# A change to a kernel

A Trainium2 kernel in raw Bass. Each change is traced through the code before it is run; then its result is given, and at the end why.

## The inputs

From the reference program:

~~~python
kernel_name = 'mk_conv_seq_d2_conv_nchw256_r4_4a30dc'
~~~

The reference program's inputs, by name, type and shape:

~~~text
x: float32 [8, 64, 32, 32]
L0_conv_ln1_scale: float32 [64]
L0_conv_ln1_bias: float32 [64]
L0_conv_w_qkv: float32 [64, 192]
L0_conv_b_qkv: float32 [192]
L0_conv_w_proj: float32 [64, 64]
L0_conv_b_proj: float32 [64]
L0_conv_rel_bias_table: float32 [225, 8]
L0_conv_ln2_scale: float32 [64]
L0_conv_ln2_bias: float32 [64]
L0_conv_w_mlp1: float32 [64, 256]
L0_conv_b_mlp1: float32 [256]
L0_conv_w_mlp2: float32 [256, 64]
L0_conv_b_mlp2: float32 [64]
L1_conv_pw1_w: float32 [64, 64]
L1_conv_pw1_b: float32 [64]
L1_conv_fc1_w: float32 [128, 64]
L1_conv_fc1_b: float32 [128]
L1_conv_fc2_w: float32 [64, 128]
L1_conv_fc2_b: float32 [64]
L1_conv_off_w: float32 [6, 64]
L1_conv_off_b: float32 [6]
L1_conv_dw3: float32 [64, 1, 3, 3]
L1_conv_dw5: float32 [64, 1, 5, 5]
L1_conv_dw7: float32 [64, 1, 7, 7]
L1_conv_pw_w: float32 [64, 192]
L1_conv_pw_b: float32 [64]
~~~

## The kernel

This version passes the check below. Parts that the changes do not touch are left out, as marked.

~~~python
import numpy as np
import concourse.bass as bass
from concourse import mybir
from contextlib import ExitStack
B, C, H, W = 8, 64, 32, 32
WS, NH, HD = 8, 8, 8
NB4 = B // 2
PIX = H * W
COLS = NB4 * PIX
G = 512
NG = COLS // G
NW = G // (WS * WS)
T = WS * WS
HIDDEN = 4 * C
KS = C // 2
KERNELS = (3, 5, 7)
TAP = 7
PAD = TAP // 2
PATCH = WS * (2 * WS - 1)
PW = W + 2 * PAD
PIMG = PW * (H + 2 * PAD)
SHIFTS = 128 // KS
NKT = (TAP + 1) // SHIFTS * TAP
SIMG = PW * (PIMG // PW - (SHIFTS - 1))
NTAP = NKT * 2
GATES = ((0, NB4 // 2), (NB4 // 2, NB4 // 2))
EPS1 = 1e-5
SCALE = float(HD) ** -0.5
# ... lines 29 to 41 left out
_CONST = {
# ... lines 43 to 60 left out
NCONST = _n
_WEIGHTS = {"vec": 16, "proj_w": 128, "mlp2_w": 2 * C, "pw1_w": 128, "fc1_w": 2 * C, "fc2_w": C, "off_w": 6,
            "off_bias": 6, "fc2_bias": C, "fuse_w": 3 * C, "taps": 3 * NTAP}
_RAW = {"qkv": 3 * 128, "proj": 128, "mlp1": HIDDEN}
def _columns(sizes):
    at, n = {}, 0
    for name, size in sizes.items():
        at[name] = (n, n + size)
        n += size
    return at, n
_WAT, NWEIGHT = _columns(_WEIGHTS)
_RAT, NRAW = _columns(_RAW)
NFIRST = _AT["average"][1]
def _constants():
    return np.ascontiguousarray(np.concatenate([np.asarray(v, np.float32) for v in _CONST.values()], axis=1))
def conv_seq_kernel(nc, d, out):
    F32, F32R = mybir.dt.float32, mybir.dt.float32r
    ALU, ACT, AX = mybir.AluOpType, mybir.ActivationFunctionType, mybir.AxisListType
    ctx = ExitStack()
    with ctx:
        attention_memory = ExitStack()
        def sb(name, shape, dt=F32, stack=ctx):
            return stack.enter_context(nc.sbuf_tensor(name, shape, dt))
        def sem(name):
            return ctx.enter_context(nc.semaphore(name))
        consts = sb("consts", [128, NCONST])
        center_average = sb("center_average", [128, 2, 128], F32R)
        def const(name):
            a, b = _AT[name]
            return consts[:, a:b]
# ... lines 91 to 94 left out
        def weight(name):
            a, b = _WAT[name]
            return weights[:, a:b]
# ... lines 98 to 107 left out
        q_bias = sb("q_bias", [128, 1])
# ... lines 109 to 115 left out
        square2, logvar2 = square_logvar2[:, 0, :], square_logvar2[:, 1, :]
# ... lines 117 to 119 left out
        h_sum = sb("h_sum", [128, NG])
        r_sum = sb("r_sum", [128, NG])
        gaps = sb("gaps", [128, 2, B])
        ones8 = sb("ones8", [B, 128])
        def at(name, shape, dt=F32):
            return sb(name, shape, dt, attention_memory)
        q_heads = at("q_heads", [128, 2, NW, NH, T])
        k_blocks = at("k_blocks", [128, 2, NW, 128])
        k_heads = at("k_heads", [128, NW, NH, T], F32R)
        q_blocks = at("q_blocks", [128, NW, 128], F32R)
        pick = at("pick", [128, NW, 128], F32R)
        minus_max = at("minus_max", [128, NH, T], F32R)
        rel = at("rel", [128, 2, NH * T], F32R)
        reverse = at("reverse", [128, 128], F32R)
        probs = at("probs", [128, NW, NH * T])
        v_blocks = at("v_blocks", [128, 2, NW * NH * 32])
        q, k, normed, rstd = (at(n, [128, G]) for n in ("q", "k", "normed", "rstd"))
        attended, projected, rstd2 = (at(n, [128, G]) for n in ("attended", "projected", "rstd2"))
        inv_sum = at("inv_sum", [128, 4 * T])
        parts = at("parts", [128, 2, G], F32R)
        normed2 = at("normed2", [128, 2, COLS], F32R)
        raw = probs[:].rearrange("p w n -> p (w n)")[:, 0:NRAW]
        qkv_raw, proj_raw, mlp1_raw = (raw[:, a:b] for a, b in _RAT.values())
        qkv_raw = qkv_raw.rearrange("p (i o) -> p i o", i=3)
# ... lines 144 to 158 left out
        def gate_memory(space, nb):
            n, a0, out = 2 * nb, 0, {}
            for name, shape in (("off_products", (n, 6)), ("greater", (n, C)), ("equal", (n, C)), ("diag", (n, C)),
                                ("score_rep", (SHIFTS, KS)), ("live", (3, n, NTAP)), ("score_row", (C,)), ("offset", (n, 6)),
                                ("gain", (n, 6)), ("shift", (n, 6)), ("pooled", (2, nb)), ("fc1_out", (n,)), ("score_col", (n,)), ("rank", (n,))):
                size = int(np.prod(shape))
                dims = " ".join("abc"[:len(shape)])
                out[name] = space[:, a0:a0 + size].rearrange(f"p ({dims}) -> p {dims}", **dict(zip("abc", shape)))
                a0 += size
            return out
        gates = (gate_memory(gate0_memory[:], GATES[0][1]), gate_memory(x1[:], GATES[1][1]))
        psum = ctx.enter_context(nc.psum_tensor("psum", [128, 8, 512], F32))
        NORM, MISC0, MISC1, MAX0, PROB0, PV = 0, 1, 2, 3, 5, 7
        S = {n: sem(n) for n in (
            "zeroed", "eps_set", "center_in", "consts_in", "x_first", "x_rest", "qkv_in", "raw_in", "weights_in", "rel_in",
            "pe_qkv_bias", "dv_qkv_bias", "qkv_ready", "pe_biases", "weights_ready", "dv_rel_high", "rel_ready", "dv_center", "dv_scaled", "dv_high",
            "x_high", "ac_x1", "po_pick", "x_low", "square_low", "x1_low", "square2_low", "dv_whole2", "dv_high2",
            "pe_xc", "pe_var", "pe_q", "pe_k", "pe_v", "pe_max", "pe_maxt", "pe_scores", "pe_pv", "pe_proj", "pe_xc2", "pe_var2",
            "ac_sq", "ac_log", "ac_rstd", "ac_q", "ac_k", "ac_v", "ac_probs", "ac_proj", "ac_sq2", "ac_log2", "ac_rstd2",
            "dv_normed", "dv_qb", "dv_kh", "dv_kb", "po_qh", "dv_max", "dv_maxt", "dv_minus", "dv_inv", "dv_att", "dv_x1", "dv_normed2",
            "pe_mlp1", "pe_mlp2", "pe_pw1", "ac_gelu", "ac_mlp", "ac_relu", "dv_x2", "dv_hsum", "dv_rsum",
            "po_images",
            "gate_dve", "gate_pe", "gate_act", "po_product", "dv_product", "dv_whole", "ac_high", "ac_first_high", "first_low_weights",
            "low_weights",
            "shift_in0", "shift_in1", "pe_conv", "dv_result", "out_done")}
        HIDDEN0, MLP, PW1, GATE, CONV0 = 3, 1, (7, 2), 0, 3
        def x_view(g, s):
            base = g * G + s * (G // 2)
            return x[:, bass.ds(base, G // 2)].rearrange("p (a w b) -> p w a b", a=WS, b=WS)
        def stripe(t, s):
            return t[:, s * (G // 2):(s + 1) * (G // 2)].rearrange("p (w a b) -> p w a b", a=WS, b=WS)
        def image_rows(part, n, b4, half):
            img = images[:, part, bass.ds(b4, 1), :].rearrange("p b (y x) -> p (b y) x", x=PW)
            return img[:, PAD + half * 16:PAD + half * 16 + 16, PAD:PAD + W]
        def taps_window(w, m):
            o = (TAP - KERNELS[m]) // 2
            w = w.rearrange("p (h x) (r o) -> p h (x r) o", h=NKT // TAP, r=2)
            return w[:, :, 2 * o:2 * (TAP - o), :]
        def factors(b4, bh, m):
            o = (TAP - KERNELS[m]) // 2
            shape = [128, NKT // TAP, 2 * KERNELS[m], C]
            tap = tap_w[:, m, bass.ds(2 * b4 + bh, 1), :]
            tap = tap.rearrange("p b (h x) -> p (b h) x", h=NKT // TAP)[:, :, 2 * o:2 * (TAP - o)]
            return tap.unsqueeze(3).to_broadcast(shape), fuse_w[:, m, :].unsqueeze(1).unsqueeze(1).to_broadcast(shape)
        GATE_STEPS, GATE_PE, GATE_ACT = 19, 3, 4
        def max_banks(n):
            return (MAX0, MAX0 + 1, MISC0) + ((PROB0, PROB0 + 1) if isinstance(n, int) and n == 0 else ())
        def low_part(engine, whole, high, low):
            return engine.tensor_tensor(low, whole, high.bitcast(F32), ALU.subtract)
        def low_of_x(engine, n):
            for s in range(2):
                ins = low_part(engine, x_view(n, s), stripe(parts[:, 0, :], s), stripe(parts[:, 1, :], s))
            ins.then_inc(S["x_low"], 1)
        def low_of_x1(engine, c):
            engine.wait_ge(S["ac_x1"], c + 1)
            low_part(engine, x1[:, bass.ds(c * G, G)], parts[:, 0, :], parts[:, 1, :]).then_inc(S["x1_low"], 1)
        def low_of_square2(engine, c):
            engine.wait_ge(S["ac_sq2"], c + 1)
            low_part(engine, square2, parts[:, 0, :], parts[:, 1, :]).then_inc(S["square2_low"], 1)
        def low_of_square(engine):
            low_part(engine, square, parts[:, 0, :], parts[:, 1, :]).then_inc(S["square_low"], 1)
        block = ctx.enter_context(nc.Block())
        @block.sync
        def _(sp):
            def load_x(b4, columns, done):
                for bh in range(2):
                    sp.dma_start(x[bh * C:(bh + 1) * C, b4 * PIX + columns.start:b4 * PIX + columns.stop],
                                 d["x"][bh * NB4 + b4, :, columns]).then_inc(done, 16)
            load_x(0, slice(0, G), S["x_first"])
            sp.dma_start(consts[:, NFIRST:], d["consts"][:, NFIRST:]).then_inc(S["consts_in"], 16)
            side = 2 * WS - 1
            run = ((WS - 1) * side + WS) * NH
            for n, name in enumerate(("rel_flipped", "rel_table")):
                src = bass.AP(d[name].tensor, d[name].offset, [[side * NH, WS], [NH, WS], [1, run]])
                sp.dma_start(rel_raw[:, n, :, :].rearrange("p f h -> p (f h)")[:, 0:run], src).then_inc(S["rel_in"], 16)
            nqkv = _RAT["qkv"][1]
            sp.dma_start(raw[:, nqkv:], d["raw"][:, nqkv:]).then_inc(S["raw_in"], 16)
            load_x(0, slice(G, PIX), S["x_rest"])
            sp.dma_start(weights[:, _WAT["vec"][1]:], d["weights"][:, _WAT["vec"][1]:]).then_inc(S["weights_in"], 16)
            for b4 in range(1, NB4):
                load_x(b4, slice(0, PIX), S["x_rest"])
            def copy_images(b4, bh):
                sp.wait_ge(S["po_images"], NB4 + 2 * b4 + 2)
                for r in range(SHIFTS):
                    src = images[bh * C:bh * C + KS, :, bass.ds(b4, 1), r * PW:r * PW + SIMG].rearrange("p l b f -> p (l b) f")
                    sp.dma_start(shifted[r * KS:(r + 1) * KS, bh, :, :].bitcast(F32), src.bitcast(F32)).then_inc(S[f"shift_in{bh}"], 16)
            def store(b4, bh):
                sp.wait_ge(S["dv_result"], 2 * b4 + bh + 1)
                sp.dma_start(out[bass.ds(bh * NB4 + b4, 1), :, :].rearrange("b c f -> (b c) f"),
                             x2[bh * C:(bh + 1) * C, bass.ds(b4 * PIX, PIX)]).then_inc(S["out_done"], 16)
            copy_images(0, 0)
            copy_images(0, 1)
            with sp.Fori(0, NB4 - 1) as i:
                for bh in range(2):
                    sp.wait_ge(S["pe_conv"], 2 * i + bh + 1)
                    copy_images(i + 1, bh)
                    store(i, bh)
            for bh in range(2):
                store(NB4 - 1, bh)
            sp.wait_ge(S["out_done"], 16 * B)
        @block.gpsimd
        def _(pool):
            pool.memset(q_blocks[:].bitcast(F32), 0.0).then_inc(S["zeroed"], 1)
            for t in (v_blocks[:], k_blocks[:], gaps[:]):
                pool.memset(t, 0.0).then_inc(S["zeroed"], 1)
            pool.memset(ones8[:], 1.0).then_inc(S["zeroed"], 1)
            def q_head(n, par, s):
                if not (isinstance(n, int) and n < 2):
                    pool.wait_ge(S["pe_scores"], NW * (n - 1))
                pool.wait_ge(S["ac_q"], n + 1)
                shape = [128, NW // 2, NH, T]
                r = slice(s * NW // 2, (s + 1) * NW // 2)
                some = q[:].rearrange("p (w t) -> p w t", t=T)[:, r]
                pool.tensor_tensor(q_heads[:, par, r], some.unsqueeze(2).to_broadcast(shape),
                                   const("head_of_channel").unsqueeze(1).unsqueeze(3).to_broadcast(shape),
                                   ALU.mult).then_inc(S["po_qh"], 1)
            def step(nxt, prev, par):
                if nxt is not None:
                    pool.wait_ge(S["x_high"], nxt + 1)
                    low_of_x(pool, nxt)
                    pool.wait_ge(S["ac_sq"], nxt + 1)
                    low_of_square(pool)
                if prev is not None:
                    low_of_x1(pool, prev)
                if nxt is not None:
                    q_head(nxt, 1 - par, 0)
                if prev is not None:
                    low_of_square2(pool, prev)
                if nxt is not None:
                    q_head(nxt, 1 - par, 1)
            pool.wait_ge(S["consts_in"], 16)
            pool.tensor_tensor(pick[:], const("window_of_row").unsqueeze(2).to_broadcast([128, NW, 128]),
                               const("same_half").unsqueeze(1).to_broadcast([128, NW, 128]), ALU.mult).then_inc(S["po_pick"], 1)
            q_head(0, 0, 0)
            q_head(0, 0, 1)
            step(1, None, 0)
            with pool.Fori(0, NG // 2 - 1) as i:
                step(2 * i + 2, 2 * i, 1)
                step(2 * i + 3, 2 * i + 1, 0)
            step(None, NG - 2, 1)
            pool.wait_ge(S["pe_scores"], NW * NG)
            for b4 in range(NB4):
                for part in range(2):
                    ins = pool.memset(images[:, part, b4, :].bitcast(F32), 0.0)
                ins.then_inc(S["po_images"], 1)
            pool.wait_ge(S["pe_pv"], 2 * NG)
            pool.memset(ones, 1.0).then_inc(S["zeroed"], 1)
            def low_image(n, b4, half):
                pool.wait_ge(S["ac_relu"], n + 1)
                pool.tensor_tensor(image_rows(1, n, b4, half), relu_out[:, half, :].rearrange("p (y x) -> p y x", x=W),
                                   image_rows(0, n, b4, half).bitcast(F32), ALU.subtract).then_inc(S["po_images"], 1)
            def products(b4, bh):
                u = 2 * b4 + bh
                if u >= 2:
                    pool.wait_ge(S["low_weights"], u - 1)
                pool.tensor_tensor(taps_window(whole_w[:, bh], 2), *factors(b4, bh, 2), ALU.mult).then_inc(S["po_product"], 1)
                if u > 0:
                    pool.wait_ge(S["dv_whole"], u)
                pool.tensor_tensor(product3[:], *factors(b4, bh, 0), ALU.mult).then_inc(S["po_product"], 1)
            def low_weights(b4, bh):
                pool.wait_ge(S["ac_high"], 2 * b4 + bh + 1)
                pool.tensor_tensor(conv_w[bh][:, 1], whole_w[:, bh], conv_w[bh][:, 0].bitcast(F32), ALU.subtract
                                   ).then_inc(S["low_weights"], 1)
# ... lines 322 to 341 left out
        NBLOCKS, NZERO = 3, 6
        @block.scalar
        def _(act):
# ... lines 345 to 348 left out
            def load_tables(which):
                act.add_instruction(mybir.InstLoadActFuncSet(name=nc.get_next_instruction_name(),
                                                             engine=mybir.EngineType.Activation, act_func_set_id=which))
            LN_AND_EXP, GELU = 6, 10
            load_tables(LN_AND_EXP)
            def high_of_x(n):
                for s in range(2):
                    ins = act.copy(stripe(parts[:, 0, :], s), x_view(n, s))
                ins.then_inc(S["x_high"], 1)
            def square_of_centered(n):
                act.wait_ge(S["pe_xc"], n + 1)
                act.activation(parts[:, 0, :], psum[:, NORM, :], ACT.Square)
                act.activation(square, psum[:, NORM, :], ACT.Square).then_inc(S["ac_sq"], 1)
            def inverse_deviation(n):
                act.wait_ge(S["pe_var"], n + 1)
                act.activation(logvar, psum[:, MISC0, :], ACT.Ln, bias=eps[:, 0:1]).then_inc(S["ac_log"], 1)
                act.wait_ge(S["ac_log"], n + 1)
                act.activation(rstd[:], logvar, ACT.Exp, scale=-0.5).then_inc(S["ac_rstd"], 1)
            def evacuate_q_and_k(n):
                act.wait_ge(S["pe_q"], n + 1)
                if not (isinstance(n, int) and n == 0):
                    act.wait_ge(S["po_qh"], 2 * n)
                act.activation(q[:], psum[:, MISC0, :], ACT.Identity, bias=q_bias[:, 0:1], scale=SCALE).then_inc(S["ac_q"], 1)
                act.wait_ge(S["pe_k"], n + 1)
                act.activation(k[:], psum[:, MISC1, :], ACT.Identity, bias=qkv_bias[:, 1:2]).then_inc(S["ac_k"], 1)
            def evacuate_v(n, par):
                act.wait_ge(S["pe_v"], n + 1)
                vb = v_blocks[:, par, :].rearrange("p (w two h e) -> p w two h e", two=2, h=NH, e=32)
                vp = psum[:, MAX0 + 1, :].rearrange("p (w b h e) -> p w b h e", b=2, h=NH, e=HD)
                for odd in range(2):
                    for bh in range(2):
                        act.copy(vb[bh * C:(bh + 1) * C, :, odd, :, bh * HD:(bh + 1) * HD],
                                 vp[odd * T:(odd + 1) * T, :, bh, :, :]).then_inc(S["ac_v"], 1)
            def exponentials(g, w):
                act.wait_ge(S["pe_scores"], NW * g + w + 1)
                act.activation(probs[:, w, :], psum[:, PROB0 + w % 2, :], ACT.Exp).then_inc(S["ac_probs"], 1)
            def evacuate_projection(c):
                act.wait_ge(S["pe_proj"], c + 1)
                act.activation(projected[:], psum[:, MISC1, :], ACT.Identity, bias=proj_bias[:, 0:1]).then_inc(S["ac_proj"], 1)
            def high_of_x1(c):
                act.wait_ge(S["dv_x1"], c + 1)
                act.copy(parts[:, 0, :], x1[:, bass.ds(c * G, G)]).then_inc(S["ac_x1"], 1)
            def square_of_centered2(c):
                act.wait_ge(S["pe_xc2"], c + 1)
                act.activation(parts[:, 0, :], psum[:, NORM, :], ACT.Square)
                act.activation(square2, psum[:, NORM, :], ACT.Square).then_inc(S["ac_sq2"], 1)
            def inverse_deviation2(c):
                act.wait_ge(S["pe_var2"], c + 1)
                act.activation(logvar2, psum[:, MISC1, :], ACT.Ln, bias=eps[:, 0:1]).then_inc(S["ac_log2"], 1)
                act.wait_ge(S["ac_log2"], c + 1)
                act.activation(rstd2[:], logvar2, ACT.Exp, scale=-0.5).then_inc(S["ac_rstd2"], 1)
            def step(g, nxt, prev, par):
                if nxt is not None:
                    high_of_x(nxt)
                    square_of_centered(nxt)
                exponentials(g, 0)
                exponentials(g, 1)
                if nxt is not None:
                    inverse_deviation(nxt)
                exponentials(g, 2)
                if prev is not None:
                    evacuate_projection(prev)
                exponentials(g, 3)
                if nxt is not None:
                    evacuate_q_and_k(nxt)
                if prev is not None:
                    high_of_x1(prev)
                if nxt is not None:
                    evacuate_v(nxt, 1 - par)
                exponentials(g, 4)
                if prev is not None:
                    square_of_centered2(prev)
                exponentials(g, 5)
                exponentials(g, 6)
                if prev is not None:
                    inverse_deviation2(prev)
                exponentials(g, 7)
# ... lines 426 to 439 left out
            def gelu(n, par, blocks=range(4)):
                for m in blocks:
                    act.wait_ge(S["pe_mlp1"], 4 * n + m + 1)
                    act.activation(hidden[:, par, m, :], psum[:, HIDDEN0 + m, :], ACT.Gelu,
                                   bias=mlp1_bias[:, m % 2:m % 2 + 1]).then_inc(S["ac_gelu"], 1)
            def evacuate_mlp(n, par):
                act.wait_ge(S["pe_mlp2"], n + 1)
                act.activation(mlp_out[:, par, :], psum[:, MLP, :], ACT.Identity, bias=vec[:, 8:9]).then_inc(S["ac_mlp"], 1)
            def relu(n, b4, half):
                act.wait_ge(S["pe_pw1"], n + 1)
                act.wait_ge(S["po_images"], n + NB4 - 1)
                bank = psum[:, PW1[half], :]
                act.activation(relu_out[:, half, :], bank, ACT.Relu, bias=vec[:, 9:10])
                act.activation(image_rows(0, n, b4, half), bank.rearrange("p (y x) -> p y x", x=W), ACT.Relu,
                               bias=vec[:, 9:10]).then_inc(S["ac_relu"], 1)
            def gate(k):
                mem, n = gates[k], 2 * GATES[k][1]
                row = mem["score_row"][0:n]
                act.wait_ge(S["gate_dve"], k * GATE_STEPS + 5)
                act.activation(row, row, ACT.Sigmoid).then_inc(S["gate_act"], 1)
                act.wait_ge(S["gate_dve"], k * GATE_STEPS + 6)
                act.activation(mem["offset"], mem["offset"], ACT.Tanh).then_inc(S["gate_act"], 1)
                act.wait_ge(S["gate_act"], k * GATE_ACT + 2)
                act.activation(mem["gain"], mem["offset"], ACT.Sigmoid).then_inc(S["gate_act"], 1)
                act.activation(mem["shift"], mem["offset"], ACT.Tanh).then_inc(S["gate_act"], 1)
            def high_weights(u, bh):
                act.wait_ge(S["dv_whole"], u + 1)
                if not (isinstance(u, int) and u < 2):
                    act.wait_ge(S["pe_conv"], u - 1)
                if isinstance(u, int) and u == 0:
                    act.copy(conv_w[bh][:, 0, 0:TAP], whole_w[:, bh, 0:TAP]).then_inc(S["ac_first_high"], 1)
                    act.copy(conv_w[bh][:, 0, TAP:], whole_w[:, bh, TAP:]).then_inc(S["ac_high"], 1)
                else:
                    act.copy(conv_w[bh][:, 0], whole_w[:, bh]).then_inc(S["ac_high"], 1)
# ... lines 474 to 508 left out
        def _(pe):
            def over_channels(bank, which):
                for part in range(2):
                    ins = pe.matmul(psum[:, bank, :], center_average[:, which, :], parts[:, part, :], start=part == 0, stop=part == 1)
                return ins
            def centered(n):
                pe.wait_ge(S["x_low"], n + 1)
                over_channels(NORM, 0).then_inc(S["pe_xc"], 1)
            def variance(n, first=False):
                pe.wait_ge(S["square_low"], n + 1)
                if not first:
                    pe.wait_ge(S["dv_maxt"], n)
                over_channels(MISC0, 1).then_inc(S["pe_var"], 1)
            def qkv(n, first=False, second=False):
                pe.wait_ge(S["dv_normed"], n + 1)
                pe.matmul(psum[:, MISC0, :], qkv_w[:, 0, :], normed[:], start=True, stop=True).then_inc(S["pe_q"], 1)
                if not (first or second):
                    pe.wait_ge(S["ac_proj"], n - 1)
                pe.matmul(psum[:, MISC1, :], qkv_w[:, 1, :], normed[:], start=True, stop=True).then_inc(S["pe_k"], 1)
                if not first:
                    pe.wait_ge(S["dv_max"], NW * n)
                for m in range(4):
                    ins = pe.matmul(psum[:, MAX0 + 1, m * 128:(m + 1) * 128], normed[:, m * 128:(m + 1) * 128],
                                    qkv_w[:, 2, :], start=True, stop=True)
                ins.then_inc(S["pe_v"], 1)
            def scores_for_max(n, w):
                if w == 0:
                    pe.wait_ge(S["dv_qb"], n + 1)
                    pe.wait_ge(S["dv_kh"], n + 1)
                if w == 1:
                    pe.wait_ge(S["ac_v"], 4 * (n + 1))
                banks = max_banks(n)
                if w >= len(banks):
                    pe.wait_ge(S["dv_max"], NW * n + w + 1 - len(banks))
                bank = psum[:, banks[w % len(banks)], :]
                pe.matmul(bank, q_blocks[:, w, :], k_heads[:, w, :, :], start=True, stop=False)
                pe.matmul(bank, reverse[:], rel[:, 0, :], start=False, stop=True).then_inc(S["pe_max"], 1)
            def transpose_maxima(n):
                pe.wait_ge(S["dv_max"], NW * (n + 1))
                pe.wait_ge(S["ac_q"], n + 1)
                pe.matmul(psum[0:C, MISC0, 0:128], maxima[:], const("ident"), start=True, stop=True).then_inc(S["pe_maxt"], 1)
            def scores(g, w, par):
                if w == 0:
                    pe.wait_ge(S["dv_kb"], g + 1)
                    pe.wait_ge(S["po_qh"], 2 * g + 1)
                    pe.wait_ge(S["dv_minus"], g + 1)
                if not (isinstance(g, int) and NW * g + w < 2):
                    pe.wait_ge(S["ac_probs"], NW * g + w - 1)
                if w == NW // 2:
                    pe.wait_ge(S["po_qh"], 2 * g + 2)
                bank = psum[:, PROB0 + w % 2, :]
                pe.matmul(bank, k_blocks[:, par, w, :], q_heads[:, par, w, :, :], start=True, stop=False)
                pe.matmul(bank, reverse[:], rel[:, 1, :], start=False, stop=False)
                pe.matmul(bank, pick[:, w, :], minus_max[:, :, :], start=False, stop=True).then_inc(S["pe_scores"], 1)
            def weighted_values(g, quad, par, between=None):
                pe.wait_ge(S["ac_probs"], NW * g + 4 * quad + 4)
                if not (isinstance(g, int) and g == 0 and quad == 0):
                    pe.wait_ge(S["dv_att"], 2 * g + quad)
                for j in range(4):
                    for hh in range(2):
                        for p in range(4):
                            w, head = 4 * quad + p, 4 * hh + j
                            at = (w * NH + head) * 32 - 16 * hh
                            pe.matmul(psum[32 * p:32 * p + 32, PV, j * T:(j + 1) * T], v_blocks[:, par, at:at + 32],
                                      probs[:, w, head * T:(head + 1) * T], start=hh == 0, stop=hh == 1)
                    if between is not None:
                        between(j)
                for hh in range(2):
                    for p in range(4):
                        w = 4 * quad + p
                        a = _AT["ones_by_head_half"][0] + 32 * hh
                        ins = pe.matmul(psum[32 * p:32 * p + 32, PV, 256:512], consts[:, a:a + 32],
                                        probs[:, w, hh * 256:(hh + 1) * 256], start=hh == 0, stop=hh == 1)
                ins.then_inc(S["pe_pv"], 1)
            def projection(c):
                pe.wait_ge(S["dv_att"], 2 * (c + 1))
                pe.matmul(psum[:, MISC1, :], proj_w, attended[:], start=True, stop=True).then_inc(S["pe_proj"], 1)
            def centered2(c):
                pe.wait_ge(S["x1_low"], c + 1)
                over_channels(NORM, 0).then_inc(S["pe_xc2"], 1)
            def variance2(c):
                pe.wait_ge(S["square2_low"], c + 1)
                if not (isinstance(c, int) and c >= NG - 2):
                    pe.wait_ge(S["ac_k"], c + 3)
                else:
                    pe.wait_ge(S["ac_proj"], c + 1)
                over_channels(MISC1, 1).then_inc(S["pe_var2"], 1)
            def other_maxima(n, j):
                for w in ((6,), (7,), (), ())[j]:
                    scores_for_max(n, w)
                if j == 3:
                    transpose_maxima(n)
            def step(g, nxt, prev, par):
                if nxt is not None:
                    centered(nxt)
                scores(g, 0, par)
                scores(g, 1, par)
                if nxt is not None:
                    variance(nxt)
                scores(g, 2, par)
                if prev is not None:
                    projection(prev)
                scores(g, 3, par)
                if nxt is not None:
                    qkv(nxt, second=isinstance(nxt, int) and nxt == 1)
                scores(g, 4, par)
                weighted_values(g, 0, par)
                if prev is not None:
                    centered2(prev)
                scores(g, 5, par)
                if nxt is not None:
                    for w in range(2):
                        scores_for_max(nxt, w)
                scores(g, 6, par)
                if prev is not None:
                    variance2(prev)
                if nxt is not None:
                    for w in range(2, 4):
                        scores_for_max(nxt, w)
                scores(g, 7, par)
                if nxt is not None:
                    for w in range(4, 6):
                        scores_for_max(nxt, w)
                weighted_values(g, 1, par, None if nxt is None else lambda j: other_maxima(nxt, j))
# ... lines 633 to 678 left out
            def pointwise1(n, half):
                pe.wait_ge(S["dv_x2"], 2 * (n + 1))
                pe.matmul(psum[:, PW1[half], :], pw1_w, x2[:, bass.ds(n * G, G)], start=True, stop=True).then_inc(S["pe_pw1"], 1)
            def gate_means(k):
                mem, n = gates[k], 2 * GATES[k][1]
                pe.wait_ge(S["gate_dve"], k * GATE_STEPS + 3)
                pe.matmul(psum[:, GATE, 8:8 + 6 * n], ones, mem["off_products"].rearrange("p b t -> p (b t)"), start=True, stop=True)
                pe.matmul(psum[:, GATE, 0:n], fc1_w, gaps[:, 0, 2 * GATES[k][0]:2 * GATES[k][0] + n], start=True,
                          stop=True).then_inc(S["gate_pe"], 1)
            def gate_scores(k):
                mem, n = gates[k], 2 * GATES[k][1]
                pe.wait_ge(S["gate_dve"], k * GATE_STEPS + 4)
                pe.matmul(psum[0:n, GATE, 64:64 + C], mem["fc1_out"], fc2_w, start=True, stop=True).then_inc(S["gate_pe"], 1)
            def gate_spread(k):
                mem, n = gates[k], 2 * GATES[k][1]
                a = _AT["batch_of_row"][0]
                pe.wait_ge(S["gate_dve"], k * GATE_STEPS + 8)
                pe.matmul(psum[:, GATE, 128:128 + n * C], ones8[0:n, :], mem["diag"][0:n], start=True, stop=True)
                pe.matmul(psum[:, GATE, 0:n], mem["score_rep"][0:n], consts[0:n, a:a + n], start=True, stop=True).then_inc(S["gate_pe"], 1)
# ... lines 698 to 753 left out
        def _(dve):
# ... lines 755 to 767 left out
            dve.wait_ge(S["dv_qkv_bias"], 1)
            dve.tensor_scalar(q_bias[:], qkv_bias[:, 0:1], SCALE, None, ALU.mult).then_inc(S["qkv_ready"], 1)
            def other_weights():
                dve.wait_ge(S["raw_in"], 16)
                dve.wait_ge(S["pe_biases"], 1)
                dve.tensor_scalar(mlp1_raw, mlp1_raw, vec[:, 2:3], None, ALU.mult).then_inc(S["dv_scaled"], 1)
                dve.wait_ge(S["dv_scaled"], 1)
                dve.tensor_copy(mlp1_w[:, 0, :], mlp1_raw).then_inc(S["dv_high"], 1)
# ... lines 776 to 779 left out
            def patches(n):
                return rel_raw[:, n, :, :].rearrange("p (a b) h -> p h a b", a=WS)[:, :, :, 0:WS]
# ... lines 782 to 794 left out
            def normalise(n):
                dve.wait_ge(S["ac_rstd"], n + 1)
                dve.tensor_tensor(normed[:], psum[:, NORM, :], rstd[:], ALU.mult).then_inc(S["dv_normed"], 1)
            def q_block(n):
                dve.wait_ge(S["ac_q"], n + 1)
                for bh in range(2):
                    r = slice(bh * C, (bh + 1) * C)
                    ins = dve.tensor_copy(q_blocks[r, :, bh * T:(bh + 1) * T], q[r, :].rearrange("p (w t) -> p w t", t=T))
                ins.then_inc(S["dv_qb"], 1)
            def k_head(n):
                dve.wait_ge(S["ac_k"], n + 1)
                for h in range(NH):
                    a = _AT["head_of_channel"][0] + h
                    ins = dve.tensor_scalar(k_heads[:, :, h, :], k[:].rearrange("p (w t) -> p w t", t=T),
                                            consts[:, a:a + 1], None, ALU.mult)
                ins.then_inc(S["dv_kh"], 1)
            def k_block(n, par):
                for bh in range(2):
                    r = slice(bh * C, (bh + 1) * C)
                    ins = dve.tensor_copy(k_blocks[r, par, :, bh * T:(bh + 1) * T], k[r, :].rearrange("p (w t) -> p w t", t=T))
                ins.then_inc(S["dv_kb"], 1)
            def take_maximum(n, w):
                dve.wait_ge(S["pe_max"], NW * n + w + 1)
                dve.tensor_reduce(maxima[:, w * NH:(w + 1) * NH], psum[:, max_banks(n)[w % len(max_banks(n))], :].rearrange("p (h t) -> p h t", t=T),
                                  AX.X, ALU.max).then_inc(S["dv_max"], 1)
            def spread_maxima(n):
                dve.wait_ge(S["pe_maxt"], n + 1)
                dve.tensor_scalar(maxima_t[0:C, :], psum[0:C, MISC0, 0:T], -1.0, None, ALU.mult)
                dve.tensor_scalar(maxima_t[C:128, :], psum[0:C, MISC0, T:2 * T], -1.0, None, ALU.mult).then_inc(S["dv_maxt"], 1)
                dve.wait_ge(S["dv_maxt"], n + 1)
                dve.tensor_tensor(minus_max[:], maxima_t[:].unsqueeze(1).to_broadcast([128, NH, T]),
                                  const("head_of_row").unsqueeze(2).to_broadcast([128, NH, T]), ALU.mult).then_inc(S["dv_minus"], 1)
            def divide_by_sums(g, quad):
                dve.wait_ge(S["pe_pv"], 2 * g + quad + 1)
                dve.reciprocal(inv_sum[:], psum[:, PV, 256:512]).then_inc(S["dv_inv"], 1)
                dve.wait_ge(S["dv_inv"], 2 * g + quad + 1)
                for j in range(4):
                    for p in range(4):
                        w = 4 * quad + p
                        ins = dve.tensor_tensor(attended[32 * j:32 * j + 32, w * T:(w + 1) * T],
                                                psum[32 * p:32 * p + 32, PV, j * T:(j + 1) * T],
                                                inv_sum[32 * p:32 * p + 32, j * T:(j + 1) * T], ALU.mult)
                ins.then_inc(S["dv_att"], 1)
            def add_residual(c):
                dve.wait_ge(S["ac_proj"], c + 1)
                for s in range(2):
                    o = x1[:, bass.ds(c * G + s * 256, 256)].rearrange("p (w a b) -> p w a b", a=WS, b=WS)
                    ins = dve.tensor_tensor(o, stripe(projected, s), x_view(c, s), ALU.add)
                ins.then_inc(S["dv_x1"], 1)
            def normalise2(c):
                dve.wait_ge(S["ac_rstd2"], c + 1)
                dve.tensor_tensor(rstd2[:], psum[:, NORM, :], rstd2[:], ALU.mult).then_inc(S["dv_whole2"], 1)
            def add_mlp(n, par):
                dve.wait_ge(S["ac_mlp"], n + 1)
                for s in range(2):
                    o = x2[:, bass.ds(n * G + s * 256, 256)].rearrange("p (a w b) -> p w a b", a=WS, b=WS)
                    i1 = x1[:, bass.ds(n * G + s * 256, 256)].rearrange("p (w a b) -> p w a b", a=WS, b=WS)
                    dve.tensor_tensor(o, stripe(mlp_out[:, par, :], s), i1, ALU.add).then_inc(S["dv_x2"], 1)
            def high_of_normed2(c):
                dve.wait_ge(S["dv_whole2"], c + 1)
                for bh in range(2):
                    r = slice(bh * C, (bh + 1) * C)
                    ins = dve.tensor_copy(normed2[r, bh, bass.ds(c * G, G)], rstd2[r, :])
                ins.then_inc(S["dv_high2"], 1)
            def low_of_normed2(c, bh):
                dve.wait_ge(S["dv_high2"], c + 1)
                r, other = slice(bh * C, (bh + 1) * C), slice((1 - bh) * C, (2 - bh) * C)
                low_part(dve, rstd2[r, :], normed2[r, bh, bass.ds(c * G, G)], normed2[other, bh, bass.ds(c * G, G)]
                         ).then_inc(S["dv_normed2"], 1)
            def step(g, nxt, prev, par):
                if nxt is not None:
                    normalise(nxt)
                if prev is not None:
                    add_residual(prev)
                if nxt is not None:
                    q_block(nxt)
                    k_head(nxt)
                    k_block(nxt, 1 - par)
                divide_by_sums(g, 0)
                if nxt is not None:
                    for w in range(3):
                        take_maximum(nxt, w)
                if prev is not None:
                    normalise2(prev)
                if nxt is not None:
                    for w in range(3, NW):
                        take_maximum(nxt, w)
                    spread_maxima(nxt)
                divide_by_sums(g, 1)
                if prev is not None:
                    high_of_normed2(prev)
                    for bh in range(2):
                        low_of_normed2(prev, bh)
            dve.wait_ge(S["ac_sq"], 1)
            low_of_square(dve)
            split_bias()
            normalise(0)
            other_weights()
            dve.wait_ge(S["zeroed"], NBLOCKS)
            q_block(0)
            k_head(0)
            k_block(0, 0)
            for w in range(NW):
                take_maximum(0, w)
            spread_maxima(0)
            step(0, 1, None, 0)
            with dve.Fori(0, NG // 2 - 1) as i:
                step(2 * i + 1, 2 * i + 2, 2 * i, 1)
# ... lines 903 to 912 left out
            def pool_image(n, b4, half):
                dve.wait_ge(S["ac_relu"], n + 1)
                dve.tensor_reduce(h_sum[:, bass.ds(n, 1)], psum[:, PW1[half], :], AX.X, ALU.add).then_inc(S["dv_hsum"], 1)
                dve.tensor_reduce(r_sum[:, bass.ds(n, 1)], relu_out[:, half, :], AX.X, ALU.add).then_inc(S["dv_rsum"], 1)
            def step_done(k, n):
                dve.wait_ge(S["gate_dve"], k * GATE_STEPS + n)
            def gate_means(k):
                mem, (b0, nb) = gates[k], GATES[k]
                dve.wait_ge(S["zeroed"], NZERO)
                dve.wait_ge(S["dv_hsum"], 2 * (b0 + nb))
                dve.wait_ge(S["dv_rsum"], 2 * (b0 + nb))
# ... lines 924 to 936 left out
                dve.tensor_tensor(mem["off_products"], gaps[:, 1, 2 * b0:2 * (b0 + nb)].unsqueeze(2).to_broadcast(full),
                                  off_w.unsqueeze(1).to_broadcast(full), ALU.mult).then_inc(S["gate_dve"], 1)
            def gate_hidden(k):
                mem, n = gates[k], 2 * GATES[k][1]
                dve.wait_ge(S["gate_pe"], k * GATE_PE + 1)
                dve.tensor_scalar(mem["fc1_out"], psum[:, GATE, 0:n], vec[:, 13:14], 0.0, ALU.add, ALU.max).then_inc(S["gate_dve"], 1)
            def gate_scores(k):
                mem, n = gates[k], 2 * GATES[k][1]
                row = mem["score_row"][0:n]
                dve.wait_ge(S["gate_pe"], k * GATE_PE + 2)
                dve.tensor_tensor(row, psum[0:n, GATE, 64:64 + C], fc2_bias[0:n], ALU.add).then_inc(S["gate_dve"], 1)
                dve.tensor_tensor(mem["offset"], psum[:, GATE, 8:8 + 6 * n].rearrange("p (b t) -> p b t", t=6),
                                  off_bias.unsqueeze(1).to_broadcast([128, n, 6]), ALU.add).then_inc(S["gate_dve"], 1)
            def gate_spread(k):
                mem, n = gates[k], 2 * GATES[k][1]
                row = mem["score_row"][0:n]
                a = _AT["batch_of_row"][0]
                dve.wait_ge(S["gate_act"], k * GATE_ACT + 1)
                dve.tensor_copy(mem["score_rep"][0:n], row[:, 0:KS].unsqueeze(1).to_broadcast([n, SHIFTS, KS])).then_inc(S["gate_dve"], 1)
                dve.tensor_tensor(mem["diag"][0:n], row.unsqueeze(1).to_broadcast([n, n, C]),
                                  consts[0:n, a:a + n].unsqueeze(2).to_broadcast([n, n, C]), ALU.mult).then_inc(S["gate_dve"], 1)
# ... lines 958 to 992 left out
            def product_of_5(b4, bh):
                dve.tensor_tensor(product5[:], *factors(b4, bh, 1), ALU.mult).then_inc(S["dv_product"], 1)
# ... lines 995 to 1016 left out
            def result(b4, bh):
                dve.wait_ge(S["pe_conv"], 2 * b4 + bh + 1)
                r = slice(bh * C, (bh + 1) * C)
                image = x2[r, bass.ds(b4 * PIX, PIX)].rearrange("p (y two x) -> p y two x", two=2, x=W)
                for parity in range(2):
                    rows = image[:, :, parity, :]
                    made = psum[parity * C:(parity + 1) * C, CONV0 + bh, :].rearrange("p (y x) -> p y x", x=W)
                    ins = dve.scalar_tensor_tensor(rows, made, vec[parity * C:(parity + 1) * C, 10:11], rows, ALU.add, ALU.add)
                ins.then_inc(S["dv_result"], 1)
# ... lines 1026 to 1064 left out
def _pack(sizes, parts):
    at, n = _columns(sizes)
    packed = np.zeros((128, n), np.float32)
    for name, blocks in parts.items():
        for row, column, v in blocks:
            v = v.reshape(len(v), -1)
            packed[row:row + v.shape[0], at[name][0] + column:at[name][0] + column + v.shape[1]] = v
    return packed
# ... lines 1073 to 1113 left out
def kernel(**inputs):
# ... lines 1115 to 1118 left out
    for name, v in _layout(inputs).items():
        v = np.ascontiguousarray(v)
        arrays[f"in_{name}"] = v
        args[name] = nc.dram_tensor(f"in_{name}", v.shape, mybir.dt.from_np(v.dtype), kind="ExternalInput").ap()
    out = nc.dram_tensor("out", (B, C, PIX), mybir.dt.float32, kind="ExternalOutput").ap()
# ... lines 1124 to 1127 left out
~~~

## The check

Each version is built for the chip and then run in the instruction-level simulator with its race detector on. The run must end, and the outputs must be finite and agree with the reference within bounds. A version can fail by a data race, a semaphore race, a deadlock, NaN or inf, wrong values, a read of memory that it has not written, or a refusal by the build. The simulator fills memory that was never written with NaN and refuses most reads of bytes that still belong to an earlier tile.

## Change 1, to the kernel above

~~~diff
--- before.py
+++ after.py
@@ -123,8 +123,8 @@
         ones8 = sb("ones8", [B, 128])
         def at(name, shape, dt=F32):
             return sb(name, shape, dt, attention_memory)
-        q_heads = at("q_heads", [128, 2, NW, NH, T])
-        k_blocks = at("k_blocks", [128, 2, NW, 128])
+        q_heads = at("q_heads", [128, 2, NW, NH, T], F32R)
+        k_blocks = at("k_blocks", [128, 2, NW, 128], F32R)
         k_heads = at("k_heads", [128, NW, NH, T], F32R)
         q_blocks = at("q_blocks", [128, NW, 128], F32R)
         pick = at("pick", [128, NW, 128], F32R)
@@ -134,7 +134,9 @@
         probs = at("probs", [128, NW, NH * T])
         v_blocks = at("v_blocks", [128, 2, NW * NH * 32])
         q, k, normed, rstd = (at(n, [128, G]) for n in ("q", "k", "normed", "rstd"))
-        attended, projected, rstd2 = (at(n, [128, G]) for n in ("attended", "projected", "rstd2"))
+        attended, rstd2 = (at(n, [128, G]) for n in ("attended", "rstd2"))
+        q_high = at("q_high", [128, G], F32R)
+        projected = square2
         inv_sum = at("inv_sum", [128, 4 * T])
         parts = at("parts", [128, 2, G], F32R)
         normed2 = at("normed2", [128, 2, COLS], F32R)
@@ -174,8 +176,8 @@
             "pe_qkv_bias", "dv_qkv_bias", "qkv_ready", "pe_biases", "weights_ready", "dv_rel_high", "rel_ready", "dv_center", "dv_scaled", "dv_high",
             "x_high", "ac_x1", "po_pick", "x_low", "square_low", "x1_low", "square2_low", "dv_whole2", "dv_high2",
             "pe_xc", "pe_var", "pe_q", "pe_k", "pe_v", "pe_max", "pe_maxt", "pe_scores", "pe_pv", "pe_proj", "pe_xc2", "pe_var2",
-            "ac_sq", "ac_log", "ac_rstd", "ac_q", "ac_k", "ac_v", "ac_probs", "ac_proj", "ac_sq2", "ac_log2", "ac_rstd2",
-            "dv_normed", "dv_qb", "dv_kh", "dv_kb", "po_qh", "dv_max", "dv_maxt", "dv_minus", "dv_inv", "dv_att", "dv_x1", "dv_normed2",
+            "ac_sq", "ac_log", "ac_rstd", "ac_q", "ac_q_high", "ac_k", "ac_v", "ac_probs", "ac_proj", "ac_sq2", "ac_log2", "ac_rstd2",
+            "dv_normed", "dv_qb", "dv_kh", "dv_kb_high", "dv_kb", "dv_q_low", "po_qh", "dv_max", "dv_maxt", "dv_minus", "dv_inv", "dv_att", "dv_x1", "dv_normed2",
             "pe_mlp1", "pe_mlp2", "pe_pw1", "ac_gelu", "ac_mlp", "ac_relu", "dv_x2", "dv_hsum", "dv_rsum",
             "po_images",
             "gate_dve", "gate_pe", "gate_act", "po_product", "dv_product", "dv_whole", "ac_high", "ac_first_high", "first_low_weights",
@@ -258,44 +260,55 @@
             sp.wait_ge(S["out_done"], 16 * B)
         @block.gpsimd
         def _(pool):
-            pool.memset(q_blocks[:].bitcast(F32), 0.0).then_inc(S["zeroed"], 1)
-            for t in (v_blocks[:], k_blocks[:], gaps[:]):
+            for t in (q_blocks[:].bitcast(F32), v_blocks[:], k_blocks[:].bitcast(F32), gaps[:]):
                 pool.memset(t, 0.0).then_inc(S["zeroed"], 1)
             pool.memset(ones8[:], 1.0).then_inc(S["zeroed"], 1)
-            def q_head(n, par, s):
-                if not (isinstance(n, int) and n < 2):
-                    pool.wait_ge(S["pe_scores"], NW * (n - 1))
-                pool.wait_ge(S["ac_q"], n + 1)
-                shape = [128, NW // 2, NH, T]
-                r = slice(s * NW // 2, (s + 1) * NW // 2)
-                some = q[:].rearrange("p (w t) -> p w t", t=T)[:, r]
-                pool.tensor_tensor(q_heads[:, par, r], some.unsqueeze(2).to_broadcast(shape),
-                                   const("head_of_channel").unsqueeze(1).unsqueeze(3).to_broadcast(shape),
-                                   ALU.mult).then_inc(S["po_qh"], 1)
-            def step(nxt, prev, par):
+            def q_head(n, s, part):
+                if part == 0:
+                    if not (isinstance(n, int) and n == 0):
+                        pool.wait_ge(S["pe_scores"], NW * (n - 1) + 2 * s + 2)
+                    pool.wait_ge(S["ac_q_high"], n + 1)
+                else:
+                    pool.wait_ge(S["dv_q_low"], n + 1)
+                shape = [128, NW // 4, NH, T]
+                r = slice(s * NW // 4, (s + 1) * NW // 4)
+                some = (q_high, q)[part][:].bitcast(F32).rearrange("p (w t) -> p w t", t=T)[:, r]
+                ins = pool.tensor_tensor(q_heads[:, part, r], some.unsqueeze(2).to_broadcast(shape),
+                                         const("head_of_channel").unsqueeze(1).unsqueeze(3).to_broadcast(shape), ALU.mult)
+                if part == 1:
+                    ins.then_inc(S["po_qh"], 1)
+            def step(g, nxt, prev):
                 if nxt is not None:
                     pool.wait_ge(S["x_high"], nxt + 1)
                     low_of_x(pool, nxt)
+                q_head(g, 2, 0)
+                if nxt is not None:
                     pool.wait_ge(S["ac_sq"], nxt + 1)
                     low_of_square(pool)
+                q_head(g, 2, 1)
+                q_head(g, 3, 0)
+                q_head(g, 3, 1)
                 if prev is not None:
                     low_of_x1(pool, prev)
                 if nxt is not None:
-                    q_head(nxt, 1 - par, 0)
+                    q_head(nxt, 0, 0)
+                    q_head(nxt, 0, 1)
                 if prev is not None:
                     low_of_square2(pool, prev)
                 if nxt is not None:
-                    q_head(nxt, 1 - par, 1)
+                    q_head(nxt, 1, 0)
+                    q_head(nxt, 1, 1)
             pool.wait_ge(S["consts_in"], 16)
             pool.tensor_tensor(pick[:], const("window_of_row").unsqueeze(2).to_broadcast([128, NW, 128]),
                                const("same_half").unsqueeze(1).to_broadcast([128, NW, 128]), ALU.mult).then_inc(S["po_pick"], 1)
-            q_head(0, 0, 0)
-            q_head(0, 0, 1)
-            step(1, None, 0)
+            for s in range(2):
+                q_head(0, s, 0)
+                q_head(0, s, 1)
+            step(0, 1, None)
             with pool.Fori(0, NG // 2 - 1) as i:
-                step(2 * i + 2, 2 * i, 1)
-                step(2 * i + 3, 2 * i + 1, 0)
-            step(None, NG - 2, 1)
+                step(2 * i + 1, 2 * i + 2, 2 * i)
+                step(2 * i + 2, 2 * i + 3, 2 * i + 1)
+            step(NG - 1, None, NG - 2)
             pool.wait_ge(S["pe_scores"], NW * NG)
             for b4 in range(NB4):
                 for part in range(2):
@@ -367,10 +380,11 @@
             def evacuate_q_and_k(n):
                 act.wait_ge(S["pe_q"], n + 1)
                 if not (isinstance(n, int) and n == 0):
-                    act.wait_ge(S["po_qh"], 2 * n)
+                    act.wait_ge(S["po_qh"], 4 * n)
                 act.activation(q[:], psum[:, MISC0, :], ACT.Identity, bias=q_bias[:, 0:1], scale=SCALE).then_inc(S["ac_q"], 1)
                 act.wait_ge(S["pe_k"], n + 1)
                 act.activation(k[:], psum[:, MISC1, :], ACT.Identity, bias=qkv_bias[:, 1:2]).then_inc(S["ac_k"], 1)
+                act.activation(q_high[:], psum[:, MISC0, :], ACT.Identity, bias=q_bias[:, 0:1], scale=SCALE).then_inc(S["ac_q_high"], 1)
             def evacuate_v(n, par):
                 act.wait_ge(S["pe_v"], n + 1)
                 vb = v_blocks[:, par, :].rearrange("p (w two h e) -> p w two h e", two=2, h=NH, e=32)
@@ -537,6 +551,8 @@
                     pe.wait_ge(S["dv_kh"], n + 1)
                 if w == 1:
                     pe.wait_ge(S["ac_v"], 4 * (n + 1))
+                if w == 2:
+                    pe.wait_ge(S["ac_q_high"], n + 1)
                 banks = max_banks(n)
                 if w >= len(banks):
                     pe.wait_ge(S["dv_max"], NW * n + w + 1 - len(banks))
@@ -545,19 +561,18 @@
                 pe.matmul(bank, reverse[:], rel[:, 0, :], start=False, stop=True).then_inc(S["pe_max"], 1)
             def transpose_maxima(n):
                 pe.wait_ge(S["dv_max"], NW * (n + 1))
-                pe.wait_ge(S["ac_q"], n + 1)
                 pe.matmul(psum[0:C, MISC0, 0:128], maxima[:], const("ident"), start=True, stop=True).then_inc(S["pe_maxt"], 1)
             def scores(g, w, par):
                 if w == 0:
                     pe.wait_ge(S["dv_kb"], g + 1)
-                    pe.wait_ge(S["po_qh"], 2 * g + 1)
                     pe.wait_ge(S["dv_minus"], g + 1)
                 if not (isinstance(g, int) and NW * g + w < 2):
                     pe.wait_ge(S["ac_probs"], NW * g + w - 1)
-                if w == NW // 2:
-                    pe.wait_ge(S["po_qh"], 2 * g + 2)
+                if w % 2 == 0:
+                    pe.wait_ge(S["po_qh"], 4 * g + w // 2 + 1)
                 bank = psum[:, PROB0 + w % 2, :]
-                pe.matmul(bank, k_blocks[:, par, w, :], q_heads[:, par, w, :, :], start=True, stop=False)
+                for k_part, q_part in ((0, 0), (0, 1), (1, 0)):
+                    pe.matmul(bank, k_blocks[:, k_part, w, :], q_heads[:, q_part, w, :, :], start=k_part + q_part == 0, stop=False)
                 pe.matmul(bank, reverse[:], rel[:, 1, :], start=False, stop=False)
                 pe.matmul(bank, pick[:, w, :], minus_max[:, :, :], start=False, stop=True).then_inc(S["pe_scores"], 1)
             def weighted_values(g, quad, par, between=None):
@@ -808,11 +823,23 @@
                     ins = dve.tensor_scalar(k_heads[:, :, h, :], k[:].rearrange("p (w t) -> p w t", t=T),
                                             consts[:, a:a + 1], None, ALU.mult)
                 ins.then_inc(S["dv_kh"], 1)
-            def k_block(n, par):
-                for bh in range(2):
-                    r = slice(bh * C, (bh + 1) * C)
-                    ins = dve.tensor_copy(k_blocks[r, par, :, bh * T:(bh + 1) * T], k[r, :].rearrange("p (w t) -> p w t", t=T))
-                ins.then_inc(S["dv_kb"], 1)
+            def q_low(n):
+                dve.wait_ge(S["ac_q_high"], n + 1)
+                low_part(dve, q[:], q_high[:], q[:]).then_inc(S["dv_q_low"], 1)
+            def k_block(n):
+                if not (isinstance(n, int) and n == 0):
+                    dve.wait_ge(S["pe_scores"], NW * n)
+                for part in range(2):
+                    if part == 1:
+                        dve.wait_ge(S["dv_kb_high"], n + 1)
+                    for bh in range(2):
+                        r = slice(bh * C, (bh + 1) * C)
+                        high, whole = k_blocks[r, 0, :, bh * T:(bh + 1) * T], k[r, :].rearrange("p (w t) -> p w t", t=T)
+                        if part == 0:
+                            ins = dve.tensor_copy(high, whole)
+                        else:
+                            ins = low_part(dve, whole, high, k_blocks[r, 1, :, bh * T:(bh + 1) * T])
+                    ins.then_inc(S["dv_kb_high" if part == 0 else "dv_kb"], 1)
             def take_maximum(n, w):
                 dve.wait_ge(S["pe_max"], NW * n + w + 1)
                 dve.tensor_reduce(maxima[:, w * NH:(w + 1) * NH], psum[:, max_banks(n)[w % len(max_banks(n))], :].rearrange("p (h t) -> p h t", t=T),
@@ -869,7 +896,7 @@
                 if nxt is not None:
                     q_block(nxt)
                     k_head(nxt)
-                    k_block(nxt, 1 - par)
+                    q_low(nxt)
                 divide_by_sums(g, 0)
                 if nxt is not None:
                     for w in range(3):
@@ -879,6 +906,8 @@
                 if nxt is not None:
                     for w in range(3, NW):
                         take_maximum(nxt, w)
+                        if w == 5:
+                            k_block(nxt)
                     spread_maxima(nxt)
                 divide_by_sums(g, 1)
                 if prev is not None:
@@ -893,7 +922,8 @@
             dve.wait_ge(S["zeroed"], NBLOCKS)
             q_block(0)
             k_head(0)
-            k_block(0, 0)
+            q_low(0)
+            k_block(0)
             for w in range(NW):
                 take_maximum(0, w)
             spread_maxima(0)
~~~

### Trace

1. The diff in order.
 - q_heads and k_blocks become F32R; their dim 1, which was parity, now means part (0 high, 1 low).
 - `projected` loses its buffer and becomes `square2`; `q_high` [128, G] F32R is added.
 - Semaphores ac_q_high, dv_kb_high and dv_q_low are added.
 - Pool: the memsets become one loop; q_head works in quarters and two parts, with po_qh now 4 per group; step is reordered.
 - ScalarE: q waits po_qh 4n; a q_high activation follows k, reading MISC0 again.
 - PE: scores_for_max w==2 waits ac_q_high; transpose_maxima drops its ac_q wait; scores makes three k·q matmuls and waits po_qh per pair.
 - DVE: q_low is added; k_block gains parts and a pe_scores wait, and moves after take_maximum 5.

2. Space. `projected` (2 KiB a partition) goes and q_high (2 KiB) comes; q_heads and k_blocks keep their sizes. The total does not grow. Three semaphores are added: S holds roughly 105 names, under the 256 on the core, of which some are reserved.

3. Is `projected = square2` usable? `square2` is square_logvar2[:, 0, :], an AP printed above, and `projected[:]` slices it again; `stripe(projected, s)` slices columns. Shape [128, 512] is implied by `act.activation(square2, psum[:, NORM, :])`. Lifetime in one step, prev = c: ScalarE writes projected(c) after pe_proj; DVE add_residual reads it and incs dv_x1; ScalarE high_of_x1 waits dv_x1 ≥ c+1, then square_of_centered2 writes square2, so the read precedes the overwrite. Next, projected(c+1) overwrites square2 whose reader is Pool low_of_square2(c). ScalarE reaches it after inverse_deviation2(c), which waits pe_var2 ≥ c+1, which waits square2_low ≥ c+1. Ordered.

4. Matmul dtypes. k_blocks and q_heads are both F32R; reverse, rel, pick and minus_max are F32R already. The group is now uniform. Pool writes q_heads F32R and DVE writes k_blocks F32R, which rounds on output as k_heads and parts already do. k_blocks memset uses `.bitcast(F32)`, as q_blocks. In low_part, `high.bitcast(F32)` on a sliced AP is used for parts slices already. `q_high[:].bitcast(F32)` and `q[:].bitcast(F32)`: the second is a same-size bitcast.

5. Numerics. score = kh·qh + kh·ql + kl·qh. q_low writes q − q_high into q in place, F32, same element positions. Pool's part 1 multiplies the remainder by head_of_channel into F32R. Dropping kl·ql loses only a second-order term. Flags: start = k_part+q_part == 0 is true for (0,0) alone. The zero blocks of k_blocks off the diagonal: both parts are memset whole, and zeroed count 3 covers q_blocks, v_blocks, k_blocks in order; DVE waits NBLOCKS = 3 before q_block(0) and k_block(0). Order of the loop is unchanged, and NZERO = 6 still counts 4+1+1.

6. In-place q against its other readers. q(n) readers: DVE q_block(n) comes earlier on DVE than q_low. In between stands k_head with its ac_k wait; the q_block read and q_low write share one in-order engine. Pool part 0 now reads q_high, part 1 waits dv_q_low. ScalarE overwriting q(n) waits po_qh ≥ 4n: groups 0..n−1 each give 4 increments, so all Pool reads of q(n−1) are finished, q_high(n−1) reads too, since part 0 precedes part 1 on Pool. Does po_qh on part 1 imply part 0 complete? The Trainium skill says in its GPSIMD page that consecutive Pool instructions do not synchronise the cores, but each core serves its own 16 partitions in order, and the semaphore fires when all eight are done; each core did its part 0 share first.

7. MISC0 reuse. The q_high activation reads MISC0 after k. Next writer of MISC0: scores_for_max bank index 2 at w = 2 (max_banks third entry, both for n=0 and others). It waits ac_q_high ≥ n+1. Later w = 5, 8.. and transpose_maxima come after on PE. For n=0, index 2 also w=2. Before that, k goes to MISC1 and v to MAX0+1. Closed. The dropped ac_q wait in transpose_maxima is covered by the w==2 wait.
 pe_q's matmul itself into MISC0 follows pe_var reading: dv_normed implies ac_rstd; unchanged. Does the q_high read have DVE company on MISC0? take_maximum(n,2) waits pe_max 3, after ac_q_high.

8. MISC1 reuse: evacuate_q_and_k's q_high does not touch it. variance2 waits ac_k ≥ c+3; unchanged.

9. q_heads single-buffered. q_head(n, s, 0) writes windows 2s, 2s+1 of part 0 after pe_scores ≥ 8(n−1)+2s+2. scores(n−1, 2s+1) increments to 8(n−1)+2s+2, so both windows were read. Part 1 follows part 0 on the same engine. n=0 has no wait and no earlier reader. k_block(n) writes both parts after pe_scores ≥ 8n, all of group n−1. dv_kb_high wait: incremented after bh=1 copy; read of high is ordered. k_blocks written by k_block(n) read by scores(n,0) waiting dv_kb ≥ n+1.
 Reading k at the later place: ScalarE's k(n+1) overwrite must follow k_block(n). It waits pe_k(n+1), which has passed qkv(n+1), issued after scores(n,3), whose scores(n,0) waited dv_kb ≥ n+1. Closed.
 q_low write versus q_high overwrite: ScalarE q_high(n+1) is after po_qh ≥ 4(n+1), which needs dv_q_low ≥ n+1. Closed.

10. Deadlock, step g with nxt = g+1. DVE: normalise, add_residual, q_block, k_head, q_low (needs ac_q_high, needs po_qh ≥ 4(g+1): Pool finishing quarters 2 and 3 of g). Pool quarter 3 of g waits pe_scores ≥ 8(g−1)+8 = 8g, finished in the prior step. In Pool's step(g): low_of_x(nxt) waits x_high(nxt), the first ScalarE item in the step; then q_head(g,2,0), then low_of_square. PE centered(nxt) precedes scores(g,0), so ScalarE's ac_sq arrives. Scores(g,0) needs po_qh ≥ 4g+1, done in Pool's previous step by quarter 0. scores(g,2) needs 4g+2, quarter 1; scores(g,4) and (g,6) need quarters 2, 3, produced before low_of_x1. Consistent.
 Pool end of step(g−1): q_head(g,0,0) waits pe_scores ≥ 8(g−1)+2 and ac_q_high(g); q_head(g,1) ≥ 8(g−1)+4. PE reaches these before qkv. dv_q_low(g) comes before divide_by_sums(g−1,0).

11. k_block(nxt) after take_maximum 5 waits pe_scores ≥ 8(g+1), scores(g,7). PE order: scores_for_max 0,1; scores 6; variance2; max 2,3; scores 7; max 4,5; weighted_values(g,1) with 6 and 7. Max 4 waits dv_max 8n+2, max 5 8n+3. scores(g,7) needs ac_probs ≥ 8g+6. DVE before k_block does normalise2(prev), needing ac_rstd2, from variance2 through Ln, placed on ScalarE before exponentials 7: not dependent on k_block. weighted_values(g,1) max 6 then needs dv_max 8n+4. No cycle. transpose needs all dv_max, after k_block, fine.
 PE max w==2 waits ac_q_high(n): ScalarE emits it before high_of_x1, evacuate_v, whose ac_v PE already awaited at w==1.

12. First trip: does the prologue break? DVE q_low(0) waits ac_q_high(0): ScalarE's evacuate_q_and_k(0), needing pe_q, pe_k. Pool's q_head(0,0,0) awaits it, then dv_q_low. The ScalarE and PE prologues are left out; their function calls carry it. Group 0's DVE runs k_block(0) before maxima; no pe_scores wait. PE max w=2 waits ac_q_high(0). Pool prologue quarter 0,1, then step(0,1,None): x_high(1) waited before q_head(0,2). ScalarE step(0) puts high_of_x(1) first. q_head(0,2) has no wait. parts sharing: high_of_x(1) writes parts after prior contents; unchanged in order.
 Fori covers i = 0..2: step(1,2,0)…step(6,7,5); last step(7,None,6). With `n` symbolic, q_head(2i+1,2,0) waits 8·2i+6: right. Integer g=1? Only symbolic in the loop; q_head(1,0,0) from step(0,1) waits pe_scores 2.

13. Parts buffer, Pool order moved. low_of_x1(prev) now follows q_head(g,3); ScalarE high_of_x1(prev) writes parts after dv_x1. Its predecessor reader, variance(nxt) on PE, is ordered through pe_var → ac_rstd. x_high(nxt+1) versus low_of_square2(prev): inverse_deviation2(prev) precedes on ScalarE. Pool reads square_low's `square` before logvar etc., guarded by pe_var as before.

14. Same-engine hazards. k_block's low part reads high across an explicit wait; DVE q_low then divide_by_sums are unrelated. q_low in place: reads q and writes q at identical addresses, two-source, so no split-port mode. ScalarE MISC0 read and PE bank traffic: while q_high reads MISC0, PE may write MAX0, MAX0+1, PROB and PV banks: other banks. DVE touches NORM or PV. No collision.

15. Later users of attention memory. The region's aliasing after release is partly unseen; sizes match, with q_high replacing projected in position shifted by order only: attended, rstd2, q_high, inv_sum. Its last access is Pool's q_head(7), before scores(7) end. rstd2 moves 2 KiB lower, still read by DVE in the final low_of_normed2(7). Whether later gate or MLP buffers overlay rstd2's new bytes early depends on allocations at lines 144–158 left out. square2 and gates: x1 and gate0 memory unaffected. No printed line shows an overlay that races.

16. Weighing. The riskiest new access is the second MISC0 read, closed by `if w == 2: pe.wait_ge(S["ac_q_high"], n + 1)`. Next is the single-buffered k_blocks, closed by pe_scores ≥ 8n and dv_kb. The residual risk is the shifted layout of rstd2 and the unprinted epilogue. No fault found; a pass is forecast.

Verdict before the run: it passes the check (chance of passing: 80 in 100).

### Result

The version failed with a data race.

~~~text
RaceCondition: Single-core race (core 0)
WRITE(q) without proper synchronization with prior op READ(q) which is DVE instruction #22, but this WRITE is only synchronized with DVE instructions through #18.
Prior Instruction I-2278 : DVE TensorCopy wait:S[ac_q]>=1 out=[dt.float32r@q_blocks_set:[[1024, 64], [128, 8], [1, 64]]] in=[dt.float32@q_set:[[512, 64], [1, 512]]] 
Current Instruction I-2290 : DVE TensorTensor wait:S[ac_q_high]>=1 out=[dt.float32@q_set:[[512, 128], [1, 512]]] in=[dt.float32@q_set:[[512, 128], [1, 512]], dt.float32@q_high_set:[[512, 128], [1, 512]]] op=AluOpType.subtract  update:S[dv_q_low]++1
~~~

## Trying a fix

The message names a write after read inside DVE. Instruction #22 (I-2278) is the first `tensor_copy` of `q_block(0)`: it reads 64 partitions of `q` after `ac_q` ≥ 1. I-2290 is `q_low(0)`, which writes all 128 partitions of `q` after `ac_q_high` ≥ 1. The write is synchronized with DVE only through #18. ScalarE's `ac_q_high` says nothing about DVE's copies, and program order alone, on which step 6 of the trace relied, is not accepted. The change's line `low_part(dve, q[:], q_high[:], q[:])` set it off, as `q` was never written by DVE before. The repair must supply completion of both copies of `q_block(n)`. The second already increments `dv_qb`, to n+1, so a wait in `q_low` suffices and covers every group. `k_block` never overwrites `k` and already waits `dv_kb_high` before reading its high part.

~~~diff
--- before.py
+++ after.py
@@ -826,4 +826,5 @@
             def q_low(n):
                 dve.wait_ge(S["ac_q_high"], n + 1)
+                dve.wait_ge(S["dv_qb"], n + 1)
                 low_part(dve, q[:], q_high[:], q[:]).then_inc(S["dv_q_low"], 1)
             def k_block(n):
~~~

Each `q_block(n)` raises `dv_qb` once, on its second copy, and stands before `q_low(n)` on DVE at both call sites, so the wait for n+1 is met and orders both reads before the write. It adds no semaphore and no memory, and cannot form a cycle because it waits only on earlier DVE work. The remaining risk is a fault this one hid, in the `projected = square2` alias or the shifted attention memory, where left-out lines decide. Chance of passing: 80 in 100.

The patched version passed the check.

The run confirms that the wait on `dv_qb` removes the reported race and that no other fault showed in the simulator; the patched version was not run on a chip. The patch cures the fault and keeps all of change 1. The copies that it waits for already stand earlier on DVE. The forecast's worry about the `projected = square2` alias and the shifted attention memory leaned on left-out lines; no fault came of it.

## Why change 1 failed

The rule comes from the message: an earlier place on DVE is not synchronization between its compute instructions, so a DVE compute instruction that overwrites what an earlier one read needs a wait or an explicit drain that shows the read complete. Before the change, the printed lines let DVE only read `q`, so no such pair arose there.

On a chip, harm looks unlikely. The Trainium skill's TensorE page calls VectorE's queue strict FIFO, and nine compute instructions stand between the first copy and the overwrite: the bh = 1 copy and eight of `k_head`. The skill's VectorE page measures a stale read-after-write, which is another hazard, and says one intervening operation removes it. Not run.

The trace in hindsight. Step 6 met the exact pair and closed it wrongly: "the q_block read and q_low write share one in-order engine". It took issue order as synchronization. The printed code hinted otherwise: before using another DVE instruction's result, it waits on DVE's own semaphores, as in `dve.wait_ge(S["dv_maxt"], n + 1)` and `dve.wait_ge(S["dv_high2"], c + 1)`, and the new `k_block` waits `dv_kb_high`. The semaphore `dv_qb` already existed; the patched version waits for it.

Step 14 checked `q_low` only against itself and `divide_by_sums`, not against the earlier reader.

Two counts were wrong without effect. Step 2 put S at roughly 105 names; the printed list gives 89 before and 92 after. Step 7 listed w = 8 for MISC0, but w ends at 7: the uses are w = 2 and 7 for n = 0, and w = 2 and 5 otherwise. Step 12 also said that q_head(0,2) has no wait: it has no `pe_scores` wait, but its part 0 waits `ac_q_high` and its part 1 waits `dv_q_low`; this too had no effect.

To carry over. When a change makes an engine overwrite in place a buffer that the same engine read earlier, look for a wait that shows the read complete. Here the count came from the later copy, and the wait on it covered the first copy too. Queue order alone did not satisfy this race detector.
